# A change to a kernel

A Trainium2 kernel in raw Bass. Each change is traced through the code before it is run; then its result is given, and at the end why.

## The inputs

From the reference program:

~~~python
kernel_name = 'mk_rec_standalone_d1_rec_r8_d6fe87'
~~~

The reference program's inputs, by name, type and shape:

~~~text
r_dense_inputs: float32 [2048, 8]
r_sparse_inputs: int32 [2048, 3]
r_seq_inputs: int32 [2048, 40, 2]
r_item_inputs: int32 [2048, 2]
L0_rec_emb_sparse: float32 [3, 12500, 64]
L0_rec_emb_seq: float32 [2, 12500, 64]
L0_rec_att_W1: float32 [512, 80]
L0_rec_att_b1: float32 [80]
L0_rec_att_W2: float32 [80, 40]
L0_rec_att_b2: float32 [40]
L0_rec_att_Wf: float32 [40, 1]
L0_rec_att_bf: float32 [1]
L0_rec_bn_gamma: float32 [456]
L0_rec_bn_beta: float32 [456]
L0_rec_bn_mean: float32 [456]
L0_rec_bn_var: float32 [456]
L0_rec_ffn_W1: float32 [456, 80]
L0_rec_ffn_b1: float32 [80]
L0_rec_ffn_a1: float32 [80]
L0_rec_ffn_W2: float32 [80, 40]
L0_rec_ffn_b2: float32 [40]
L0_rec_ffn_a2: float32 [40]
L0_rec_out_W: float32 [40, 1]
L0_rec_out_b: float32 [1]
~~~

## The kernel

This version passes the check below.

~~~python
from contextlib import ExitStack
import concourse.bass as bass
from concourse import mybir
F32 = mybir.dt.float32
I32 = mybir.dt.int32
BF16 = mybir.dt.bfloat16
ALU = mybir.AluOpType
ACT = mybir.ActivationFunctionType
AX = mybir.AxisListType
P = 128
MASKED = -2.0 ** 32 + 1
BN_EPS = 0.001
def build(nc, dense, sparse, seq, item, emb_sparse, emb_seq, att_w1, att_b1, att_w2, att_b2, att_wf, att_bf,
          bn_gamma, bn_beta, bn_mean, bn_var, ffn_w1, ffn_b1, ffn_a1, ffn_w2, ffn_b2, ffn_a2, out_w, out_b, identity, out):
    ROWS, L, NB = seq.shape
    V, E = emb_seq.shape[1:]
    NS, ND = sparse.shape[1], dense.shape[1]
    D = NB * E
    A1, A2 = att_w2.shape
    H1, H2 = ffn_w2.shape
    TILES = ROWS // P
    PAIRS = TILES // 2
    G = 4
    GROUPS = L // G
    N = G * P
    SEQ, NX = L * NB, L * NB + NB
    W = 2 * P
    EARLY = 7
    UP = 64
    MP = 3
    LAST = GROUPS - 1
    SD = L - MP
    MC = MP * P
    MK = MP * NB
    VH = V // 2
    CH = -(-VH // P)
    FULL = VH // CH
    SHORT = VH - FULL * CH
    SPLITS = 3
    HOTS = 14
    PER = 6
    assert FULL == P - 1 and 0 < SHORT < CH and (2 * CH) % HOTS == 0 and (EARLY + 1) * PER < CH and V % 2 == 0 and MP == G - 1
    assert D == P and A2 <= UP and TILES % 2 == 0 and GROUPS % 2 == 0 and EARLY == 7 and GROUPS == 10
    key_rows = nc.dram_tensor("key_rows", (2, (TILES + 1) * MK, P), F32).ap()
    seq_table = emb_seq.rearrange("n v e -> (n v) e")
    sparse_table = emb_sparse.rearrange("n v e -> (n v) e")
    USER, ITEM, DENSE = (0, D), (D, D), (2 * D, ND)
    SPARSE_A, SPARSE_B = (2 * D + ND, 2 * E), (2 * D + ND + 2 * E, (NS - 2) * E)
    CHUNKS = [USER, ITEM, DENSE, SPARSE_A, SPARSE_B]
    ctx = ExitStack()
    with ctx:
        def sb(name, shape, dt=F32):
            return ctx.enter_context(nc.sbuf_tensor(name, shape, dt))
        def ps(name):
            return ctx.enter_context(nc.psum_tensor(name, [P, 512], F32))
        def sem(name):
            return ctx.enter_context(nc.semaphore(name))
        raw = sb("raw", [P, TILES + 1, NX], I32)
        raw_sparse = sb("raw_sparse", [P, TILES, NS], I32)
        idx_sparse = sb("idx_sparse", [P, TILES, NS], I32)
        wrap = sb("wrap", [P, NX])
        table_start = sb("table_start", [P, NX])
        idx = [sb(f"idx{h}", [P, NX], I32) for h in range(2)]
        masked = [sb(f"masked{h}", [P, L], I32) for h in range(2)]
        masked_logit = sb("masked_logit", [P, L])
        hist = sb("hist", [P, 2, L * D])
        stage = sb("stage", [P, 2, CH * E])
        split = [sb(f"split{n}", [P, CH, SPLITS, 2 * E], BF16) for n in range(NB)]
        hot = stage.rearrange("p s e -> p (s e)").bitcast(BF16)[:, 0:HOTS * NB * MC].rearrange("p (h c) -> p h c", h=HOTS)
        pool = stage.rearrange("p s e -> p (s e)")
        spare = HOTS * NB * MC // 2
        keys = [sb(f"keys{h}", [P, 2, NB * MC]) for h in range(2)]
        RB, RC = 3, NB * MC // 3
        rel = [sb(f"rel{h}", [P, RB, RC + 8], BF16) for h in range(2)]
        lane = sb("lane", [P, 1], I32)
        lane_key = sb("lane_key", [P, 1])
        upper = sb("upper", [P, 1])
        fold = sb("fold", [P, E])
        picked = sb("picked", [P, NB, MC])
        wrap_sparse = picked[:, 0, 0:TILES * NS].rearrange("p (t n) -> p t n", n=NS)
        items = sb("items", [P, 2, D])
        sparse_rows = sb("sparse_rows", [P, TILES, NS * E])
        dense_rows = sb("dense_rows", [P, TILES + 1, ND])
        dense_now = sb("dense_now", [P, 2, ND])
        ident = sb("ident", [P, P])
        w1_raw = sb("w1_raw", [P, 4, A1])
        w1_item = sb("w1_item", [P, A1])
        w1_hist = sb("w1_hist", [P, A1])
        w1_prod = w1_raw[:, 3, :]
        b1 = sb("b1", [A1, 1])
        w2 = sb("w2", [A1, UP])
        b2 = sb("b2", [P, 1])
        wf = sb("wf", [P, 2])
        bf = sb("bf", [P, 1])
        fw1 = sb("fw1", [P, len(CHUNKS), H1])
        fb1 = sb("fb1", [H1, 1])
        fa1 = sb("fa1", [H1, 1])
        fw2 = sb("fw2", [H1, H2])
        fb2 = sb("fb2", [H2, 1])
        fa2 = sb("fa2", [H2, 1])
        ow = sb("ow", [H2, 1])
        ob = sb("ob", [1, 1])
        bn = sb("bn", [P, 4, len(CHUNKS)])
        bn_x = sb("bn_x", [P, 3, len(CHUNKS)])
        std = sb("std", [P, len(CHUNKS)])
        eps = sb("eps", [P, 1])
        bn_scale = sb("bn_scale", [P, len(CHUNKS)])
        bn_shift = sb("bn_shift", [P, len(CHUNKS)])
        hist_t = sb("hist_t", [P, 2, N])
        prod_t = sb("prod_t", [P, 2, N])
        hidden1 = sb("hidden1", [A1, 2, N])
        hidden2 = pool[:, spare:spare + N // 2]
        KEYS = (TILES + 1) * MK
        early_use = prod_t.rearrange("p s n -> p (s n)")
        key_raw = early_use[:, 0:KEYS].rearrange("p (t m) -> p t m", m=MK)
        key_half = early_use[:, KEYS:3 * KEYS].rearrange("p (k m) -> p k m", k=2)
        key_t = early_use[0:KEYS, 3 * KEYS:3 * KEYS + 2 * P].rearrange("r (k b) -> r k b", k=2)
        item_t = sb("item_t", [P, P])
        item_part = sb("item_part", [A1, P])
        logit = sb("logit", [P, L])
        neg_max_early = sb("neg_max_early", [P, 1])
        neg_max_late = sb("neg_max_late", [P, 1])
        neg_max = sb("neg_max", [P, 1])
        weight = sb("weight", [P, L])
        total_early = sb("total_early", [P, 1])
        total_late = sb("total_late", [P, 1])
        rescale = sb("rescale", [P, 1])
        total = sb("total", [P, 1])
        inv_total = sb("inv_total", [P, 1])
        early_sum, odd_sum, user = (pool[:, spare + N // 2 + i * D:spare + N // 2 + (i + 1) * D] for i in range(3))
        x = [sb(f"x{h}", [P, 3, P]) for h in range(2)]
        part = sb("part", [H1, P + ROWS])
        x_sparse = pool[:, 0:2 * W].rearrange("p (k w) -> p k w", k=2)
        z1, n1, y1 = (pool[0:H1, (2 + i) * W:(3 + i) * W] for i in range(3))
        z2, n2, y2 = (pool[0:H2, (5 + i) * W:(6 + i) * W] for i in range(3))
        score = pool[0:1, 8 * W:8 * W + ROWS]
        assert 8 * W + ROWS <= spare and spare + N // 2 + 3 * D <= 2 * CH * E
        turned = [ps(f"turned{s}") for s in range(2)]
        pre1 = [ps(f"pre1{s}") for s in range(2)]
        mid = ps("mid")
        sums = ps("sums")
        grown = [ps(f"grown{n}") for n in range(NB)]
        pre2, logits = mid[:, 0:N // 2], mid[:, N // 2:N // 2 + L]
        even_acc, odd_acc = sums[:, 0:D], sums[:, D:2 * D]
        idx_loaded = sem("idx_loaded")
        idx_rest_loaded = sem("idx_rest_loaded")
        att_weights_loaded = sem("att_weights_loaded")
        ffn_weights_loaded = sem("ffn_weights_loaded")
        stored = sem("stored")
        padded = sem("padded")
        dense_ready = sem("dense_ready")
        ident_ready = sem("ident_ready")
        w1_ready = sem("w1_ready")
        bn_step = sem("bn_step")
        bn_ready = sem("bn_ready")
        std_ready = sem("std_ready")
        idx_ready = sem("idx_ready")
        idx_step = sem("idx_step")
        items_landed = [sem(f"items_landed{h}") for h in range(2)]
        sparse_landed = [sem(f"sparse_landed{p}") for p in range(PAIRS)]
        group_landed = [sem(f"group_landed{s}") for s in range(2)]
        eighth_landed = [sem(f"eighth_landed{h}") for h in range(2)]
        last_landed = [sem(f"last_landed{h}") for h in range(2)]
        lane_numbered = sem("lane_numbered")
        fold_ready = sem("fold_ready")
        group_ready = sem("group_ready")
        tile_consumed = sem("tile_consumed")
        group_turned = sem("group_turned")
        group_copied = sem("group_copied")
        product_ready = sem("product_ready")
        layer1_done = sem("layer1_done")
        item_added = sem("item_added")
        hidden1_ready = sem("hidden1_ready")
        layer2_done = sem("layer2_done")
        hidden2_ready = sem("hidden2_ready")
        item_turned = sem("item_turned")
        item_copied = sem("item_copied")
        item_part_done = sem("item_part_done")
        item_part_ready = sem("item_part_ready")
        logits_done = sem("logits_done")
        softmax_step = sem("softmax_step")
        early_logits_done = sem("early_logits_done")
        early_max_ready = sem("early_max_ready")
        early_weights_ready = sem("early_weights_ready")
        early_sum_step = sem("early_sum_step")
        max_ready = sem("max_ready")
        weights_ready = sem("weights_ready")
        merge_step = sem("merge_step")
        sum_step = sem("sum_step")
        user_step = sem("user_step")
        user_ready = sem("user_ready")
        sparse_idx_step = sem("sparse_idx_step")
        sparse_idx_ready = sem("sparse_idx_ready")
        stage_cleared = sem("stage_cleared")
        table_staged = [sem(f"table_staged{s}") for s in range(2)]
        high_ready = sem("high_ready")
        rest_ready = sem("rest_ready")
        middle_ready = sem("middle_ready")
        piece_ready = sem("piece_ready")
        key_step = sem("key_step")
        keys_ready = sem("keys_ready")
        keys_turned = sem("keys_turned")
        keys_copied = sem("keys_copied")
        keys_stored = sem("keys_stored")
        keys_landed = [sem(f"keys_landed{h}") for h in range(2)]
        lanes_ready = sem("lanes_ready")
        rel_ready = sem("rel_ready")
        rel_used = sem("rel_used")
        hot_ready = sem("hot_ready")
        hot_used = sem("hot_used")
        grown_done = sem("grown_done")
        picked_ready = sem("picked_ready")
        rows_turned = sem("rows_turned")
        rows_copied = sem("rows_copied")
        sparse_turned = sem("sparse_turned")
        sparse_copied = sem("sparse_copied")
        part_done = sem("part_done")
        part_ready = sem("part_ready")
        user_turned = sem("user_turned")
        user_copied = sem("user_copied")
        ffn1_done = sem("ffn1_done")
        z1_step = sem("z1_step")
        y1_ready = sem("y1_ready")
        ffn2_done = sem("ffn2_done")
        z2_ready = sem("z2_ready")
        n2_ready = sem("n2_ready")
        y2_ready = sem("y2_ready")
        score_done = sem("score_done")
        score_ready = sem("score_ready")
        def wait(eng, semaphore, count):
            eng.wait_ge(semaphore, count)
            eng.nop(nofuse=True)
        block = ctx.enter_context(nc.Block())
        @block.sync
        def _(sp):
            seq_t = seq.rearrange("(t p) l n -> p t (l n)", p=P)
            item_tiles = item.rearrange("(t p) n -> p t n", p=P)
            sparse_tiles = sparse.rearrange("(t p) n -> p t n", p=P)
            with nc.allow_non_contiguous_dma(reason="short index rows and vectors by partition"):
                sp.dma_start(raw[:, 0, 0:SEQ], seq_t[:, 0, :]).then_inc(idx_loaded, 16)
                sp.dma_start(raw[:, 0, SEQ:NX], item_tiles[:, 0, :]).then_inc(idx_loaded, 16)
                sp.dma_start(ident[:, :], identity).then_inc(ident_ready, 16)
                sp.dma_start(w1_raw[:, :, :], att_w1.rearrange("(c p) n -> p c n", p=P)).then_inc(att_weights_loaded, 16)
                sp.dma_start(b1[:, :], att_b1.rearrange("(p o) -> p o", o=1)).then_inc(att_weights_loaded, 16)
                sp.wait_ge(padded, 1)
                sp.dma_start(w2[:, 0:A2], att_w2).then_inc(att_weights_loaded, 16)
                for half in range(2):
                    rows = slice(UP * half, UP * half + A2)
                    sp.dma_start(b2[rows, :], att_b2.rearrange("(p o) -> p o", o=1)).then_inc(att_weights_loaded, 16)
                    sp.dma_start(wf[rows, half:half + 1], att_wf).then_inc(att_weights_loaded, 16)
                sp.dma_start(bf[:, :], att_bf.rearrange("(p o) -> p o", o=1).broadcast_to([P, 1]))\
                    .then_inc(att_weights_loaded, 16)
                sp.dma_start(raw[:, 1:TILES, 0:SEQ], seq_t[:, 1:TILES, :]).then_inc(idx_rest_loaded, 16)
                sp.dma_start(raw[:, 1:TILES, SEQ:NX], item_tiles[:, 1:TILES, :]).then_inc(idx_rest_loaded, 16)
                sp.dma_start(raw_sparse[:, :, :], sparse_tiles).then_inc(idx_rest_loaded, 16)
                sp.dma_start(dense_rows[:, 0:TILES, :], dense.rearrange("(t p) n -> p t n", p=P)).then_inc(ffn_weights_loaded, 16)
                for c, (first, k) in enumerate(CHUNKS):
                    sp.dma_start(fw1[0:k, c, :], ffn_w1[first:first + k, :]).then_inc(ffn_weights_loaded, 16)
                    for v, vector in enumerate((bn_gamma, bn_beta, bn_mean, bn_var)):
                        sp.dma_start(bn[0:k, v, c:c + 1], vector[first:first + k].rearrange("(p o) -> p o", o=1))\
                            .then_inc(ffn_weights_loaded, 16)
                for tile, vector in ((fb1, ffn_b1), (fa1, ffn_a1), (fb2, ffn_b2), (fa2, ffn_a2), (ob, out_b)):
                    sp.dma_start(tile[:, :], vector.rearrange("(p o) -> p o", o=1)).then_inc(ffn_weights_loaded, 16)
                sp.dma_start(fw2[:, :], ffn_w2).then_inc(ffn_weights_loaded, 16)
                sp.dma_start(ow[:, :], out_w).then_inc(ffn_weights_loaded, 16)
            def load_keys(half, tile):
                for kind in range(2):
                    rows = key_rows[kind, bass.ds(tile * MK, MK), :].rearrange("m b -> (m b)")
                    sp.dma_start(keys[half][:, kind, :], rows.unsqueeze(0).broadcast_to([P, MK * P]))\
                        .then_inc(keys_landed[half], 16)
            sp.wait_ge(keys_stored, 16)
            load_keys(0, 0)
            load_keys(1, 1)
            with sp.Fori(0, PAIRS - 1) as pair:
                for half in range(2):
                    sp.wait_ge(picked_ready, pair * 2 + (half + 1))
                    load_keys(half, pair * 2 + (half + 2))
            sp.wait_ge(picked_ready, TILES - 1)
            load_keys(0, TILES)
            sp.wait_ge(score_ready, PAIRS)
            sp.dma_start(out.rearrange("r o -> o r"), score[:, :]).then_inc(stored, 16)
            sp.wait_ge(stored, 16)
        ATT_LOADS = 16 * 8
        FFN_LOADS = 16 * (1 + 5 * len(CHUNKS) + 7)
        @block.gpsimd
        def _(gp):
            def gather(rows, table, index, landed):
                gp.indirect_dma_start(rows, None, table, bass.IndirectOffsetOnAxis(ap=index, axis=0)).then_inc(landed, 16)
            gp.iota(lane[:, :], [[0, 1]], base=0, channel_multiplier=1).then_inc(lane_numbered, 1)
            with gp.Fori(0, PAIRS) as pair:
                for half in range(2):
                    tile = pair * 2 + half
                    wait(gp, idx_ready, tile + 1)
                    wait(gp, tile_consumed, tile + 2)
                    for n in range(NB):
                        gather(items[:, half, n * E:(n + 1) * E], seq_table, idx[half][:, SEQ + n:SEQ + n + 1],
                               items_landed[half])
                    for g in range(GROUPS):
                        if g == LAST:
                            landed = last_landed[half]
                        elif g == LAST - 1:
                            landed = eighth_landed[half]
                        else:
                            landed = group_landed[g % 2]
                        for k in range(NB if g == LAST else G * NB):
                            if 0 < g < LAST and k == 6:
                                used = (LAST - 1) // 2
                                gp.wait_ge(group_landed[(g - 1) % 2], 16 * G * NB * (tile * used + (g - 1) // 2 + 1))
                                gp.nop(nofuse=True).then_inc(group_ready, 1)
                            c = g * G * NB + k
                            gather(hist[:, half, c * E:(c + 1) * E], seq_table, idx[half][:, c:c + 1], landed)
            gp.wait_ge(sparse_idx_ready, 1)
            for tile in range(TILES):
                for n in range(NS):
                    gather(sparse_rows[:, tile, n * E:(n + 1) * E], sparse_table, idx_sparse[:, tile, n:n + 1],
                           sparse_landed[tile // 2])
        @block.tensor
        def _(pe):
            pe.sem_inc(tile_consumed, 2)
            pe.wait_ge(ident_ready, 16)
            pe.wait_ge(att_weights_loaded, ATT_LOADS)
            pe.wait_ge(w1_ready, 1)
            pe.sem_inc(hot_used, HOTS)
            pe.wait_ge(keys_ready, 1)
            for kind in range(2):
                last = nc.tensor.transpose(grown[1][0:(TILES + 1) * MK, kind * P:(kind + 1) * P], key_half[:, kind, :],
                                           ident[:, :])
            last.then_inc(keys_turned, 1)
            pe.wait_ge(fold_ready, 1)
            pe.wait_ge(keys_copied, 1)
            def finish(done, half):
                pe.wait_ge(user_ready, done)
                nc.tensor.transpose(mid[:, 3 * P:4 * P], user[:, :], ident[:, :]).then_inc(user_turned, 1)
                pe.wait_ge(user_copied, done)
                pe.sem_inc(tile_consumed, 1)
                for c in (1, 2, 0):
                    k = CHUNKS[c][1]
                    last = nc.tensor.matmul(mid[0:H1, 0:P], fw1[0:k, c, :], x[half][0:k, c, :], start=(c == 1), stop=(c == 0))
                last.then_inc(part_done, 1)
            pe.wait_ge(piece_ready, 2 * NB)
            with pe.Fori(0, PAIRS) as pair:
                for half in range(2):
                    tile = pair * 2 + half
                    base = tile * GROUPS
                    def turn_group(g):
                        if g < LAST - 1:
                            pe.wait_ge(group_ready, tile * (LAST - 1) + (g + 1))
                        elif g == LAST - 1:
                            pe.wait_ge(eighth_landed[half], 16 * G * NB * (pair + 1))
                        else:
                            pe.wait_ge(last_landed[half], 16 * NB * (pair + 1))
                        for j in range(1 if g == LAST else G):
                            step = g * G + j
                            last = nc.tensor.transpose(turned[g % 2][:, j * P:(j + 1) * P],
                                                       hist[:, half, step * D:(step + 1) * D], ident[:, :])
                        if g == LAST:
                            pe.wait_ge(picked_ready, tile + 1)
                            for n in range(NB):
                                last = nc.tensor.matmul(turned[g % 2][n * E:(n + 1) * E, P:N], fold[:, :], picked[:, n, :],
                                                        start=True, stop=True)
                        last.then_inc(group_turned, 1)
                    def grow(first, end):
                        for c in range(first, end):
                            slot = (half * CH + c) % HOTS
                            pe.wait_ge(hot_ready, tile * CH + (c + 1))
                            for n in range(NB):
                                for k in range(SPLITS):
                                    last = nc.tensor.matmul(grown[n][:, 0:MC], split[n][:, c, k, :],
                                                            hot[:, slot, n * MC:(n + 1) * MC],
                                                            start=(c == 0 and k == 0), stop=(c == CH - 1 and k == SPLITS - 1))
                            last.then_inc(hot_used, 1)
                    def turn_rows():
                        for j in range(MP):
                            last = nc.tensor.transpose(grown[0][:, j * P:(j + 1) * P], hist_t[:, LAST % 2, (j + 1) * P:(j + 2) * P],
                                                       ident[:, :])
                        last.then_inc(rows_turned, 1)
                    def layer1(g):
                        pe.wait_ge(group_copied, base + (g + 1))
                        nc.tensor.matmul(pre1[g % 2][0:A1, :], w1_hist[:, :], hist_t[:, g % 2, :], start=True, stop=False)
                        pe.wait_ge(product_ready, base + (g + 1))
                        nc.tensor.matmul(pre1[g % 2][0:A1, :], w1_prod, prod_t[:, g % 2, :], start=False, stop=True)\
                            .then_inc(layer1_done, 1)
                    def layer2(g):
                        pe.wait_ge(hidden1_ready, base + (g + 1))
                        for k in range(2):
                            last = nc.tensor.matmul(pre2[UP * k:UP * (k + 1), :], w2[:, :],
                                                    hidden1[:, g % 2, k * N // 2:(k + 1) * N // 2], start=True, stop=True)
                        last.then_inc(layer2_done, 1)
                    def logits_of(g):
                        pe.wait_ge(hidden2_ready, base + (g + 1))
                        for j in range(2):
                            last = nc.tensor.matmul(logits[:, g * G + 2 * j:g * G + 2 * j + 2],
                                                    hidden2[:, j * P:(j + 1) * P], wf[:, :], start=True, stop=True)
                        return last
                    pe.wait_ge(rows_copied, tile + 1)
                    grow(0, PER)
                    pe.wait_ge(items_landed[half], 16 * NB * (pair + 1))
                    pe.wait_ge(dense_ready, tile + 1)
                    pe.wait_ge(softmax_step, tile * 4 + 1)
                    nc.tensor.transpose(mid[:, 0:P], items[:, half, :], ident[:, :])
                    nc.tensor.transpose(mid[0:ND, P:2 * P], dense_now[:, half, :], ident[:, :]).then_inc(item_turned, 1)
                    turn_group(0)
                    pe.wait_ge(item_copied, tile + 1)
                    nc.tensor.matmul(mid[0:A1, 0:P], w1_item[:, :], item_t[:, :], start=True, stop=True)\
                        .then_inc(item_part_done, 1)
                    for g in range(EARLY):
                        if g + 1 < EARLY:
                            turn_group(g + 1)
                        grow(g * PER + 6, g * PER + 8)
                        layer1(g)
                        grow(g * PER + 8, g * PER + 10)
                        if g == 0:
                            pe.wait_ge(item_part_ready, tile + 1)
                            finish(tile + 1, 1 - half)
                        if g >= 2:
                            logits_of(g - 2)
                        if g == 1:
                            pe.wait_ge(part_ready, tile + 1)
                        if g >= 1:
                            layer2(g - 1)
                        grow(g * PER + 10, g * PER + 12)
                    logits_of(EARLY - 2)
                    layer2(EARLY - 1)
                    logits_of(EARLY - 1).then_inc(early_logits_done, 1)
                    turn_group(EARLY)
                    grow((EARLY + 1) * PER, CH)
                    layer1(EARLY)
                    pe.wait_ge(softmax_step, tile * 4 + 3)
                    layer2(EARLY)
                    logits_of(EARLY)
                    turn_group(EARLY + 1)
                    layer1(EARLY + 1)
                    turn_group(EARLY + 2)
                    layer1(EARLY + 2)
                    turn_rows()
                    layer2(EARLY + 1)
                    logits_of(EARLY + 1)
                    layer2(EARLY + 2)
                    logits_of(EARLY + 2).then_inc(logits_done, 1)
            finish(TILES + 1, 1)
            pe.wait_ge(part_ready, TILES + 1)
            def turn_sparse(p):
                pe.wait_ge(sparse_landed[p], 2 * 16 * NS)
                for h in range(2):
                    rows = sparse_rows[:, 2 * p + h, :]
                    nc.tensor.transpose(turned[0][:, h * P:(h + 1) * P], rows[:, 0:2 * E], ident[:, :])
                    last = nc.tensor.transpose(turned[0][0:SPARSE_B[1], W + h * P:W + (h + 1) * P], rows[:, 2 * E:NS * E],
                                               ident[:, :])
                last.then_inc(sparse_turned, 1)
            def ffn1(p):
                pe.wait_ge(sparse_copied, p + 1)
                nc.tensor.matmul(pre1[0][0:H1, 0:W], fw1[:, 3, :], x_sparse[:, 0, :], start=True, stop=False)
                nc.tensor.matmul(pre1[0][0:H1, 0:W], fw1[0:SPARSE_B[1], 4, :], x_sparse[0:SPARSE_B[1], 1, :], start=False,
                                 stop=True).then_inc(ffn1_done, 1)
            def ffn2(p):
                pe.wait_ge(y1_ready, p + 1)
                nc.tensor.matmul(pre2[0:H2, 0:W], fw2[:, :], y1[:, :], start=True, stop=True).then_inc(ffn2_done, 1)
            def output(p):
                pe.wait_ge(y2_ready, p + 1)
                if p > 0:
                    pe.wait_ge(score_ready, p)
                nc.tensor.matmul(sums[0:1, 0:W], ow[:, :], y2[:, :], start=True, stop=True).then_inc(score_done, 1)
            for p in range(PAIRS):
                turn_sparse(p)
                if p > 0:
                    ffn2(p - 1)
                ffn1(p)
                if p > 0:
                    output(p - 1)
            ffn2(PAIRS - 1)
            output(PAIRS - 1)
        @block.scalar
        def _(act):
            act.sem_inc(rows_copied, 1)
            def load_piece(q):
                n, first, slot = q // 2, q % 2 * VH, q % 2
                body = emb_seq[n, first:first + FULL * CH, :].rearrange("(p c) e -> p (c e)", c=CH)
                tail = emb_seq[n, first + FULL * CH:first + VH, :].rearrange("c e -> (c e)").unsqueeze(0)
                act.dma_start(stage[0:112, slot, :], body[0:112, :]).then_inc(table_staged[slot], 16)
                act.dma_start(stage[112:FULL, slot, :], body[112:FULL, :]).then_inc(table_staged[slot], 16)
                act.dma_start(stage[FULL:P, slot, 0:SHORT * E], tail).then_inc(table_staged[slot], 16)
            def split_piece(q, k):
                n, h, slot = q // 2, q % 2, q % 2
                return nc.scalar.copy(split[n][:, :, k, h * E:(h + 1) * E], stage[:, slot, :].rearrange("p (c e) -> p c e", e=E))
            act.wait_ge(idx_loaded, 32)
            act.wait_ge(stage_cleared, 1)
            load_piece(0)
            load_piece(1)
            act.wait_ge(keys_turned, 1)
            nc.scalar.copy(key_t[:, :, :], grown[1][0:(TILES + 1) * MK, 0:2 * P].rearrange("r (k b) -> r k b", k=2))\
                .then_inc(keys_copied, 1)
            act.wait_ge(keys_copied, 1)
            act.dma_start(key_rows.rearrange("k r b -> r k b"), key_t[:, :, :]).then_inc(keys_stored, 16)
            for n in range(NB):
                for h in range(2):
                    act.wait_ge(table_staged[h], 48 * (n + 1))
                    split_piece(2 * n + h, 0).then_inc(high_ready, 1)
                for h in range(2):
                    act.wait_ge(rest_ready, 2 * n + h + 1)
                    split_piece(2 * n + h, 1).then_inc(middle_ready, 1)
                for h in range(2):
                    if n + 1 < NB:
                        act.wait_ge(piece_ready, 2 * n + h + 1)
                        load_piece(2 * (n + 1) + h)
            act.wait_ge(ffn_weights_loaded, FFN_LOADS)
            act.wait_ge(padded, 1)
            nc.scalar.activation(std[:, :], bn[:, 3, :], ACT.Sqrt, bias=eps[:, :]).then_inc(std_ready, 1)
            act.wait_ge(bn_ready, 1)
            def normalised(to, c, region):
                k = CHUNKS[c][1]
                return nc.scalar.activation(to, region, ACT.Identity, scale=bn_scale[0:k, c:c + 1],
                                            bias=bn_shift[0:k, c:c + 1])
            def relate(half):
                return nc.scalar.activation(rel[half][:, :, 0:RC], keys[half][:, 0, :].rearrange("p (a b) -> p a b", a=RB),
                                            ACT.Identity, bias=lane_key[:, :])
            def finish(done, half):
                act.wait_ge(user_turned, done)
                normalised(x[half][:, 0, :], 0, mid[:, 3 * P:4 * P]).then_inc(user_copied, 1)
                wait(act, part_done, done)
                return nc.scalar.activation(part[:, bass.ds((done - 1) * P, P)], mid[0:H1, 0:P], ACT.Identity, bias=fb1[:, :])
            act.wait_ge(lanes_ready, 1)
            act.wait_ge(keys_landed[0], 32)
            relate(0).then_inc(rel_ready, 1)
            with act.Fori(0, PAIRS) as pair:
                for half in range(2):
                    tile = pair * 2 + half
                    base = tile * GROUPS
                    def copy_group(g, slot):
                        act.wait_ge(group_turned, base + (g + 1))
                        nc.scalar.copy(hist_t[:, slot, :], turned[slot][:, :]).then_inc(group_copied, 1)
                    def sigmoid1(g, slot):
                        act.wait_ge(item_added, base + (g + 1))
                        nc.scalar.activation(hidden1[:, slot, :], pre1[slot][0:A1, :], ACT.Sigmoid).then_inc(hidden1_ready, 1)
                    def sigmoid2(g):
                        act.wait_ge(layer2_done, base + (g + 1))
                        nc.scalar.activation(hidden2[:, :], pre2[:, :], ACT.Sigmoid, bias=b2[:, :])\
                            .then_inc(hidden2_ready, 1)
                    act.wait_ge(item_turned, tile + 1)
                    nc.scalar.copy(item_t[:, :], mid[:, 0:P])
                    normalised(x[half][:, 1, :], 1, mid[:, 0:P])
                    normalised(x[half][0:ND, 2, :], 2, mid[0:ND, P:2 * P]).then_inc(item_copied, 1)
                    copy_group(0, 0)
                    act.wait_ge(item_part_done, tile + 1)
                    nc.scalar.activation(item_part[:, :], mid[0:A1, 0:P], ACT.Identity, bias=b1[:, :])\
                        .then_inc(item_part_ready, 1)
                    copy_group(1, 1)
                    finish(tile + 1, 1 - half).then_inc(part_ready, 1)
                    sigmoid1(0, 0)
                    copy_group(2, 0)
                    sigmoid1(1, 1)
                    for g in range(2, EARLY - 1):
                        sigmoid2(g - 2)
                        copy_group(g + 1, 1 - g % 2)
                        sigmoid1(g, g % 2)
                    act.wait_ge(keys_landed[1 - half], 32 * (pair + (1 + half)))
                    act.wait_ge(rel_used, tile + 1)
                    relate(1 - half).then_inc(rel_ready, 1)
                    sigmoid2(EARLY - 3)
                    sigmoid1(EARLY - 1, 0)
                    sigmoid2(EARLY - 2)
                    sigmoid2(EARLY - 1)
                    copy_group(EARLY, EARLY % 2)
                    act.preload_act_table(ACT.Exp)
                    act.wait_ge(early_max_ready, tile + 1)
                    nc.scalar.activation(weight[:, 0:EARLY * G], logit[:, 0:EARLY * G], ACT.Exp, bias=neg_max_early[:, :],
                                         accum_out=total_early[:, :]).then_inc(early_weights_ready, 1)
                    act.preload_act_table(ACT.Sigmoid)
                    sigmoid1(EARLY, 1)
                    sigmoid2(EARLY)
                    copy_group(EARLY + 1, 0)
                    sigmoid1(EARLY + 1, 0)
                    copy_group(EARLY + 2, 1)
                    sigmoid2(EARLY + 1)
                    sigmoid1(EARLY + 2, 1)
                    act.wait_ge(rows_turned, tile + 1)
                    nc.scalar.copy(hist[:, half, SD * D:L * D], grown[0][:, 0:MC]).then_inc(rows_copied, 1)
                    sigmoid2(EARLY + 2)
                    act.preload_act_table(ACT.Exp)
                    act.wait_ge(max_ready, tile + 1)
                    nc.scalar.activation(rescale[:, :], neg_max_early[:, :], ACT.Exp, bias=neg_max[:, :], scale=-1.0)
                    nc.scalar.activation(weight[:, EARLY * G:L], logit[:, EARLY * G:L], ACT.Exp, bias=neg_max[:, :],
                                         accum_out=total_late[:, :]).then_inc(weights_ready, 1)
                    act.preload_act_table(ACT.Sigmoid)
            finish(TILES + 1, 1).then_inc(part_ready, 1)
            def copy_sparse(p):
                act.wait_ge(sparse_turned, p + 1)
                k = SPARSE_B[1]
                normalised(x_sparse[:, 0, :], 3, turned[0][:, 0:W])
                normalised(x_sparse[0:k, 1, :], 4, turned[0][0:k, W:2 * W]).then_inc(sparse_copied, 1)
            def add_bias2(p):
                act.wait_ge(ffn2_done, p + 1)
                nc.scalar.activation(z2[:, :], pre2[0:H2, 0:W], ACT.Identity, bias=fb2[:, :]).then_inc(z2_ready, 1)
            def score_of(p):
                wait(act, score_done, p + 1)
                nc.scalar.activation(score[:, bass.ds(p * W, W)], sums[0:1, 0:W], ACT.Sigmoid, bias=ob[:, :])\
                    .then_inc(score_ready, 1)
            copy_sparse(0)
            with act.Fori(1, PAIRS) as p:
                copy_sparse(p)
                add_bias2(p - 1)
                score_of(p - 1)
            add_bias2(PAIRS - 1)
            score_of(PAIRS - 1)
        @block.vector
        def _(dve):
            dve.sem_inc(rel_used, 1)
            for slot in range(2):
                last = nc.vector.memset(stage[3 * P // 4:P, slot, SHORT * E:CH * E], 0.0)
            last.then_inc(stage_cleared, 1)
            nc.vector.memset(w2[:, :], 0.0)
            nc.vector.memset(b2[:, :], 0.0)
            nc.vector.memset(wf[:, :], 0.0)
            nc.vector.memset(bn[:, :, :], 1.0)
            nc.vector.memset(raw[:, TILES, :], 0)
            nc.vector.memset(dense_rows[:, TILES, :], 0.0)
            for h in range(2):
                nc.vector.memset(x[h][:, :, :], 0.0)
            dve.sem_inc(softmax_step, 2)
            nc.vector.memset(masked_logit[:, :], MASKED)
            nc.vector.memset(eps[:, :], BN_EPS)
            for n in range(NB):
                last = nc.vector.memset(table_start[:, n:NX:NB], float(n * V))
            last.then_inc(padded, 1)
            dve.wait_ge(padded, 1)
            def row_numbers(tile, half):
                before = tile * 3
                nc.vector.tensor_scalar(wrap[:, :], raw[:, tile, :], 0.0, float(V), ALU.is_lt, ALU.mult).then_inc(idx_step, 1)
                dve.wait_ge(idx_step, before + 1)
                nc.vector.tensor_tensor(wrap[:, :], wrap[:, :], raw[:, tile, :], ALU.add).then_inc(idx_step, 1)
                dve.wait_ge(idx_step, before + 2)
                nc.vector.tensor_scalar(wrap[:, :], wrap[:, :], 0.0, float(V - 1), ALU.max, ALU.min).then_inc(idx_step, 1)
                dve.wait_ge(idx_step, before + 3)
                nc.vector.tensor_tensor(idx[half][:, :], wrap[:, :], table_start[:, :], ALU.add).then_inc(idx_ready, 1)
                nc.vector.tensor_scalar(masked[half][:, :].rearrange("p (g j k) -> p g j k", j=2, k=2),
                                        raw[:, tile, 0:SEQ:NB].rearrange("p (g k j) -> p g j k", k=2, j=2),
                                        0.0, None, ALU.is_equal)
            dve.wait_ge(idx_loaded, 32)
            row_numbers(0, 0)
            dve.wait_ge(att_weights_loaded, ATT_LOADS)
            nc.vector.tensor_tensor(w1_item[:, :], w1_raw[:, 0, :], w1_raw[:, 2, :], ALU.add)
            nc.vector.tensor_tensor(w1_hist[:, :], w1_raw[:, 1, :], w1_raw[:, 2, :], ALU.subtract).then_inc(w1_ready, 1)
            dve.wait_ge(lane_numbered, 1)
            nc.vector.tensor_scalar(upper[:, :], lane[:, :], float(E), None, ALU.is_ge)
            nc.vector.tensor_scalar(lane_key[:, :], lane[:, :], -float(CH), None, ALU.mult).then_inc(lanes_ready, 1)
            dve.wait_ge(ident_ready, 16)
            nc.vector.tensor_tensor(fold[:, :], ident[:, 0:E], ident[:, E:2 * E], ALU.add).then_inc(fold_ready, 1)
            key_steps = [0]
            def key_done(instruction):
                key_steps[0] += 1
                instruction.then_inc(key_step, 1)
                dve.wait_ge(key_step, key_steps[0])
            chosen = raw[:, :, SD * NB:L * NB]
            upper_half, key = (key_half[:, k, :].rearrange("p (t n j) -> p t j n", n=NB, j=MP) for k in (1, 0))
            as_read = key_raw[:, :, :].rearrange("p t (j n) -> p t j n", n=NB)
            dve.wait_ge(idx_rest_loaded, 48)
            key_done(nc.vector.tensor_scalar(key_raw[:, :, :], chosen, 0.0, float(V), ALU.is_lt, ALU.mult))
            key_done(nc.vector.tensor_tensor(key_raw[:, :, :], key_raw[:, :, :], chosen, ALU.add))
            key_done(nc.vector.tensor_scalar(key_raw[:, :, :], key_raw[:, :, :], 0.0, float(V - 1), ALU.max, ALU.min))
            for t in range(TILES + 1):
                last = nc.vector.tensor_scalar(upper_half[:, t, :, :], as_read[:, t, :, :], float(VH), None, ALU.is_ge)
            key_done(last)
            for t in range(TILES + 1):
                last = nc.vector.scalar_tensor_tensor(key[:, t, :, :], upper_half[:, t, :, :], -float(VH), as_read[:, t, :, :],
                                                      ALU.mult, ALU.add)
            last.then_inc(keys_ready, 1)
            for n in range(NB):
                for h in range(2):
                    dve.wait_ge(high_ready, 2 * n + h + 1)
                    whole = stage[:, h, :].rearrange("p (c e) -> p c e", e=E)
                    nc.vector.tensor_tensor(whole, whole, split[n][:, :, 0, h * E:(h + 1) * E], ALU.subtract)\
                        .then_inc(rest_ready, 1)
                for h in range(2):
                    dve.wait_ge(middle_ready, 2 * n + h + 1)
                    whole = stage[:, h, :].rearrange("p (c e) -> p c e", e=E)
                    nc.vector.tensor_tensor(split[n][:, :, 2, h * E:(h + 1) * E], whole, split[n][:, :, 1, h * E:(h + 1) * E],
                                            ALU.subtract).then_inc(piece_ready, 1)
            v, r, t = (bn_x[:, i, :] for i in range(3))
            steps = [0]
            def settled(instruction):
                steps[0] += 1
                instruction.then_inc(bn_step, 1)
                dve.wait_ge(bn_step, steps[0])
            dve.wait_ge(ffn_weights_loaded, FFN_LOADS)
            settled(nc.vector.tensor_scalar(v, bn[:, 3, :], BN_EPS, None, ALU.add))
            dve.wait_ge(std_ready, 1)
            settled(nc.vector.reciprocal(r, std[:, :]))
            settled(nc.vector.tensor_tensor(t, r, r, ALU.mult))
            settled(nc.vector.tensor_tensor(t, t, v, ALU.mult))
            settled(nc.vector.tensor_scalar(t, t, -0.5, 1.5, ALU.mult, ALU.add))
            settled(nc.vector.tensor_tensor(r, r, t, ALU.mult))
            settled(nc.vector.tensor_tensor(bn_scale[:, :], bn[:, 0, :], r, ALU.mult))
            settled(nc.vector.tensor_tensor(t, bn[:, 2, :], bn_scale[:, :], ALU.mult))
            nc.vector.tensor_tensor(bn_shift[:, :], bn[:, 1, :], t, ALU.subtract).then_inc(bn_ready, 1)
            dve.wait_ge(idx_rest_loaded, 48)
            nc.vector.tensor_scalar(wrap_sparse[:, :, :], raw_sparse[:, :, :], 0.0, float(V), ALU.is_lt, ALU.mult)\
                .then_inc(sparse_idx_step, 1)
            dve.wait_ge(sparse_idx_step, 1)
            nc.vector.tensor_tensor(wrap_sparse[:, :, :], wrap_sparse[:, :, :], raw_sparse[:, :, :], ALU.add)\
                .then_inc(sparse_idx_step, 1)
            dve.wait_ge(sparse_idx_step, 2)
            nc.vector.tensor_scalar(wrap_sparse[:, :, :], wrap_sparse[:, :, :], 0.0, float(V - 1), ALU.max, ALU.min)\
                .then_inc(sparse_idx_step, 1)
            dve.wait_ge(sparse_idx_step, 3)
            for n in range(NS):
                last = nc.vector.tensor_scalar(idx_sparse[:, :, n], wrap_sparse[:, :, n], float(n * V), None, ALU.add)
            last.then_inc(sparse_idx_ready, 1)
            nc.vector.tensor_copy(dense_now[:, 0, :], dense_rows[:, 0, :]).then_inc(dense_ready, 1)
            def heat(tile, half, first, end):
                for c in range(first, end):
                    slot = (half * CH + c) % HOTS
                    dve.wait_ge(hot_used, tile * CH + (c + 1))
                    last = nc.vector.tensor_scalar(hot[:, slot, :], rel[half][:, :, 0:RC], float(c), None, ALU.is_equal)
                    last.then_inc(hot_ready, 1)
                if end == CH:
                    dve.wait_ge(hot_ready, tile * CH + CH)
                    dve.sem_inc(rel_used, 1)
            dve.wait_ge(rel_ready, 1)
            heat(0, 0, 0, 12)
            dve.sem_inc(user_ready, 1)
            with dve.Fori(0, PAIRS) as pair:
                for half in range(2):
                    tile = pair * 2 + half
                    base = tile * GROUPS
                    def product(g, slot):
                        dve.wait_ge(group_copied, base + (g + 1))
                        nc.vector.tensor_tensor(prod_t[:, slot, :].rearrange("p (l b) -> p l b", b=P),
                                                turned[slot][:, :].rearrange("p (l b) -> p l b", b=P),
                                                item_t[:, :].unsqueeze(1).broadcast_to([P, G, P]), ALU.mult)\
                            .then_inc(product_ready, 1)
                    def add_item(g, slot):
                        dve.wait_ge(layer1_done, base + (g + 1))
                        columns = pre1[slot][0:A1, :].rearrange("p (l b) -> p l b", b=P)
                        nc.vector.tensor_tensor(columns, columns, item_part[:, :].unsqueeze(1).broadcast_to([A1, G, P]),
                                                ALU.add).then_inc(item_added, 1)
                    def pick():
                        dve.wait_ge(hot_used, tile * CH + (CH + HOTS))
                        for n in range(NB):
                            last = nc.vector.scalar_tensor_tensor(picked[:, n, :], keys[half][:, 1, n * MC:(n + 1) * MC],
                                                                  upper[:, :], grown[n][:, 0:MC], ALU.is_equal, ALU.mult)
                        last.then_inc(picked_ready, 1)
                    row_numbers(tile + 1, 1 - half)
                    nc.vector.tensor_copy(dense_now[:, 1 - half, :], dense_rows[:, tile + 1, :]).then_inc(dense_ready, 1)
                    wait(dve, item_copied, tile + 1)
                    product(0, 0)
                    product(1, 1)
                    heat(tile, half, 12, 18)
                    wait(dve, item_part_ready, tile + 1)
                    add_item(0, 0)
                    product(2, 0)
                    heat(tile, half, 18, 21)
                    add_item(1, 1)
                    heat(tile, half, 21, 24)
                    for g in range(2, EARLY - 1):
                        product(g + 1, 1 - g % 2)
                        heat(tile, half, PER * g + 12, PER * g + 15)
                        add_item(g, g % 2)
                        heat(tile, half, PER * g + 15, PER * g + 18)
                    add_item(EARLY - 1, 0)
                    heat(tile, half, PER * EARLY + 6, CH)
                    def masked_logits(part, step_before):
                        nc.vector.tensor_scalar(logit[:, part], logits[:, part], bf[:, :], None, ALU.add).then_inc(softmax_step, 1)
                        wait(dve, softmax_step, step_before + 1)
                        nc.vector.copy_predicated(logit[:, part], masked[half][:, part], masked_logit[:, part])\
                            .then_inc(softmax_step, 1)
                        dve.wait_ge(softmax_step, step_before + 2)
                    before = tile * L
                    def add_group(g, begin=(None, None)):
                        for k in range(G):
                            row = hist[:, half, (g * G + k) * D:(g * G + k + 1) * D]
                            column = g * G + k // 2 + 2 * (k % 2)
                            by = weight[:, column:column + 1]
                            acc = odd_acc if k % 2 else even_acc
                            if k < 2 and begin[k] == "empty":
                                nc.vector.tensor_scalar(acc, row, by, None, ALU.mult).then_inc(sum_step, 1)
                            elif k < 2 and begin[k] == "early_sum":
                                nc.vector.scalar_tensor_tensor(acc, row, by, early_sum[:, :], ALU.mult, ALU.add)\
                                    .then_inc(sum_step, 1)
                            else:
                                dve.wait_ge(sum_step, before + (g * G + k - 1))
                                nc.vector.scalar_tensor_tensor(acc, row, by, acc, ALU.mult, ALU.add).then_inc(sum_step, 1)
                    early, late = slice(0, EARLY * G), slice(EARLY * G, L)
                    dve.wait_ge(early_logits_done, tile + 1)
                    masked_logits(early, tile * 4 + 2)
                    nc.vector.tensor_reduce(neg_max_early[:, :], logit[:, early], AX.X, ALU.max, negate=True)\
                        .then_inc(early_max_ready, 1)
                    product(EARLY, EARLY % 2)
                    wait(dve, early_weights_ready, tile + 1)
                    add_group(0, begin=("empty", "empty"))
                    add_group(1)
                    add_item(EARLY, EARLY % 2)
                    add_group(2)
                    pick()
                    add_group(3)
                    product(EARLY + 1, (EARLY + 1) % 2)
                    add_group(4)
                    add_group(5)
                    add_item(EARLY + 1, (EARLY + 1) % 2)
                    product(EARLY + 2, (EARLY + 2) % 2)
                    add_group(6)
                    dve.wait_ge(sum_step, before + EARLY * G)
                    nc.vector.tensor_copy(odd_sum[:, :], odd_acc).then_inc(early_sum_step, 1)
                    dve.wait_ge(early_sum_step, tile * 3 + 1)
                    nc.vector.tensor_tensor(early_sum[:, :], even_acc, odd_sum[:, :], ALU.add).then_inc(early_sum_step, 1)
                    add_item(EARLY + 2, (EARLY + 2) % 2)
                    dve.wait_ge(rel_ready, tile + 2)
                    heat(tile + 1, 1 - half, 0, 6)
                    dve.wait_ge(logits_done, tile + 1)
                    masked_logits(late, tile * 4 + 4)
                    nc.vector.tensor_reduce(neg_max_late[:, :], logit[:, late], AX.X, ALU.max, negate=True).then_inc(merge_step, 1)
                    dve.wait_ge(merge_step, tile * 2 + 1)
                    nc.vector.tensor_tensor(neg_max[:, :], neg_max_early[:, :], neg_max_late[:, :], ALU.min).then_inc(max_ready, 1)
                    heat(tile + 1, 1 - half, 6, 12)
                    wait(dve, weights_ready, tile + 1)
                    nc.vector.tensor_scalar(early_sum[:, :], early_sum[:, :], rescale[:, :], None, ALU.mult)\
                        .then_inc(early_sum_step, 1)
                    nc.vector.scalar_tensor_tensor(total[:, :], total_early[:, :], rescale[:, :], total_late[:, :],
                                                   ALU.mult, ALU.add).then_inc(merge_step, 1)
                    dve.wait_ge(early_sum_step, tile * 3 + 3)
                    add_group(EARLY, begin=("early_sum", "empty"))
                    dve.wait_ge(merge_step, tile * 2 + 2)
                    nc.vector.reciprocal(inv_total[:, :], total[:, :])
                    for g in range(EARLY + 1, LAST):
                        add_group(g)
                    dve.wait_ge(rows_copied, tile + 2)
                    add_group(LAST)
                    dve.wait_ge(sum_step, before + L)
                    nc.vector.tensor_scalar(odd_sum[:, :], odd_acc, inv_total[:, :], None, ALU.mult).then_inc(user_step, 1)
                    dve.wait_ge(user_step, tile + 1)
                    nc.vector.scalar_tensor_tensor(user[:, :], even_acc, inv_total[:, :], odd_sum[:, :], ALU.mult, ALU.add)\
                        .then_inc(user_ready, 1)
            def prelu1(p):
                dve.wait_ge(ffn1_done, p + 1)
                nc.vector.tensor_tensor(z1[:, :], pre1[0][0:H1, 0:W], part[:, bass.ds(p * W + P, W)], ALU.add).then_inc(z1_step, 1)
                dve.wait_ge(z1_step, 2 * p + 1)
                nc.vector.tensor_scalar(n1[:, :], z1[:, :], 0.0, fa1[:, :], ALU.min, ALU.mult).then_inc(z1_step, 1)
                dve.wait_ge(z1_step, 2 * p + 2)
                nc.vector.scalar_tensor_tensor(y1[:, :], z1[:, :], 0.0, n1[:, :], ALU.max, ALU.add).then_inc(y1_ready, 1)
            def prelu2(p):
                dve.wait_ge(z2_ready, p + 1)
                nc.vector.tensor_scalar(n2[:, :], z2[:, :], 0.0, fa2[:, :], ALU.min, ALU.mult).then_inc(n2_ready, 1)
                dve.wait_ge(n2_ready, p + 1)
                nc.vector.scalar_tensor_tensor(y2[:, :], z2[:, :], 0.0, n2[:, :], ALU.max, ALU.add).then_inc(y2_ready, 1)
            dve.wait_ge(part_ready, TILES + 1)
            prelu1(0)
            with dve.Fori(1, PAIRS) as p:
                prelu2(p - 1)
                prelu1(p)
            prelu2(PAIRS - 1)
INPUTS = ["r_dense_inputs", "r_sparse_inputs", "r_seq_inputs", "r_item_inputs", "L0_rec_emb_sparse", "L0_rec_emb_seq",
          "L0_rec_att_W1", "L0_rec_att_b1", "L0_rec_att_W2", "L0_rec_att_b2", "L0_rec_att_Wf", "L0_rec_att_bf",
          "L0_rec_bn_gamma", "L0_rec_bn_beta", "L0_rec_bn_mean", "L0_rec_bn_var", "L0_rec_ffn_W1", "L0_rec_ffn_b1",
          "L0_rec_ffn_a1", "L0_rec_ffn_W2", "L0_rec_ffn_b2", "L0_rec_ffn_a2", "L0_rec_out_W", "L0_rec_out_b"]
def kernel(**inputs):
    import numpy as _np
    import concourse.bacc as _bacc
    from concourse import mybir as _mybir
    from concourse.bass_utils import run_bass_kernel_spmd as _run
    nc = _bacc.Bacc("TRN2", target_bir_lowering=False, num_devices=1)
    arrays, args = {}, []
    for name in INPUTS:
        a = _np.ascontiguousarray(inputs[name])
        arrays[f"in_{name}_dram"] = a
        args.append(nc.dram_tensor(f"in_{name}_dram", a.shape, _mybir.dt.from_np(a.dtype), kind="ExternalInput").ap())
    arrays["identity_dram"] = _np.eye(128, dtype=_np.float32)
    args.append(nc.dram_tensor("identity_dram", (128, 128), _mybir.dt.float32, kind="ExternalInput").ap())
    rows = inputs["r_dense_inputs"].shape[0]
    args.append(nc.dram_tensor("out_0_dram", (rows, 1), _mybir.dt.float32, kind="ExternalOutput").ap())
    build(nc, *args)
    r = _run(nc, [arrays], core_ids=[0])
    return r.results[0]["out_0_dram"]
~~~

## The check

Each version is built for the chip and then run in the instruction-level simulator with its race detector on. The run must end, and the outputs must be finite and agree with the reference within bounds. A version can fail by a data race, a semaphore race, a deadlock, NaN or inf, wrong values, a read of memory that it has not written, or a refusal by the build. The simulator fills memory that was never written with NaN and refuses most reads of bytes that still belong to an earlier tile. The race detector takes semaphore waits and drains, with what follows from them, as order. Queue order serves between TensorE's matmuls and transposes, except in the row-tile case below; on another engine it does not order a compute instruction's write after an earlier compute instruction's read, whatever the distance. It also counts as data races, when nothing orders them, two engines on one PSUM bank and 32-partition quadrant, reads included; two matmuls from different row tiles of one tiling mode into one bank and quadrant; and two Pool instructions in which different Q7 cores both read or both write the same 16 partitions, the cores being counted from each operand's start partition. A wait on an engine's compute instruction covers its earlier compute instructions. Most reads of SBUF or PSUM bytes last written under another tensor's name are refused, padding included.

## Change 1, to the kernel above

~~~diff
--- before.py
+++ after.py
@@ -803,13 +803,12 @@
                     nc.vector.tensor_tensor(early_sum[:, :], even_acc, odd_sum[:, :], ALU.add).then_inc(early_sum_step, 1)
                     add_item(EARLY + 2, (EARLY + 2) % 2)
                     dve.wait_ge(rel_ready, tile + 2)
-                    heat(tile + 1, 1 - half, 0, 6)
+                    heat(tile + 1, 1 - half, 0, 12)
                     dve.wait_ge(logits_done, tile + 1)
                     masked_logits(late, tile * 4 + 4)
                     nc.vector.tensor_reduce(neg_max_late[:, :], logit[:, late], AX.X, ALU.max, negate=True).then_inc(merge_step, 1)
                     dve.wait_ge(merge_step, tile * 2 + 1)
                     nc.vector.tensor_tensor(neg_max[:, :], neg_max_early[:, :], neg_max_late[:, :], ALU.min).then_inc(max_ready, 1)
-                    heat(tile + 1, 1 - half, 6, 12)
                     wait(dve, weights_ready, tile + 1)
                     nc.vector.tensor_scalar(early_sum[:, :], early_sum[:, :], rescale[:, :], None, ALU.mult)\
                         .then_inc(early_sum_step, 1)
~~~

### Trace

1. The diff has two hunks, both in the vector engine's tile loop.
   - The first widens `heat(tile + 1, 1 - half, 0, 6)`, placed before the `logits_done` wait, to range 0 to 12. It touches `hot` slots, `rel[1 - half]`, `hot_used` and `hot_ready`.
   - The second removes `heat(tile + 1, 1 - half, 6, 12)` between the `max_ready` increment and `wait(dve, weights_ready, tile + 1)`. It touches the same objects.

2. Count of the calls. For tile 0 the preamble makes 0..12. In the loop come 12..18, 18..21, 21..24, then `PER * g + 12` to `PER * g + 18` for g = 2..5 (24..48), then `PER * EARLY + 6` = 48 to `CH`. The next tile's columns 0..12 follow, now in one call. Each column is made exactly once, in rising order, so `hot_ready` reaches the same totals in the same order. The asserted `(EARLY + 1) * PER < CH` gives CH > 48, so `end == CH` is false for 12 and `rel_used` gains nothing.

3. Can columns 6..11 block on `hot_used` before the `logits_done` wait, so that two engines wait on each other? Column c waits for `(tile+1) * CH + c + 1`. PE gave `sem_inc(hot_used, HOTS)`, 14, at the start, so c = 11 needs (tile+1)*CH + 12 - 14 = (tile+1)*CH - 2 finished steps: all but two of this tile's. Earlier in the same vector stream, `pick()` waits for `tile * CH + (CH + HOTS)`, which is (tile+1)*CH + 14. That exceeds the value for every c up to 11. The twelve waits are already met when reached, for tile 0, a middle tile and the last. No new wait on PE arises.

4. Is a slot overwritten while a matmul reads it? The slot is `((1 - half) * CH + c) % HOTS`. Since `(2 * CH) % HOTS == 0`, the slot sequence runs on without a break across tiles and pairs. The previous use of a slot is 14 steps earlier, and the `pick()` wait covers all of this tile's steps, whose `hot_used` increments sit on matmuls. The earlier vector write to that slot precedes the reading matmul through `hot_ready`. The order holds for both accesses.

5. Is `rel[1 - half]` ready six columns earlier than before? The line above the call is `dve.wait_ge(rel_ready, tile + 2)`. ACT issues `relate(1 - half)` with its increment in the middle of the same tile; the first `relate(0)` makes the count 1 and tile 0 makes it 2. The wait therefore covers that write for all twelve columns. The next write of that buffer comes two tiles later, behind `rel_used`, which rises only after the tile's last column and its `hot_ready` wait. That order is untouched.

6. Did the removed block carry an order for its neighbours? After `neg_max` the stream now reaches the `weights_ready` wait directly. ACT increments `weights_ready` after `act.wait_ge(max_ready, tile + 1)`, so that wait reaches back over the `neg_max` write and everything earlier on the vector engine, `early_sum` included. `rescale` and `total_late` come from ACT before that increment. The removed `hot_used` waits asked for less than `pick()` had already obtained, so no edge to PE disappears.

7. Does PE or ACT starve because vector work moved earlier? PE goes towards `logits_done` through `layer1(EARLY + 2)`, which needs `product(EARLY + 2)`, and through `sigmoid1(EARLY + 2)`, which needs `add_item(EARLY + 2)`. Both are issued before the widened call. Late logits arrive a little later to the softmax; only time changes.

8. The last tile calls `heat(TILES, 0, 0, 12)` and leaves twelve slots unread; `x_sparse`, `z1` and `score` lie over `hot` in `pool`. Could ACT's `copy_sparse` overlap those writes? PE's last `finish(TILES + 1, 1)` waits `user_ready`, incremented by the final vector instruction of the last tile, and ACT's `finish` follows through `user_turned`. The writes are now even further ahead of `user_ready`, and ACT's sparse writes come after. The unread slots were also made before the change and no later `wait` counts them.

9. Operands are the same as before: bf16 `rel` in SBUF to bf16 `hot` in SBUF, one source, float immediates. No PSUM bank is touched by the moved instructions, and no space grows.

10. The move alters only when six comparisons run. The riskiest new access is the write of slots for columns 6..11 before `logits_done`; it is closed by `dve.wait_ge(hot_used, tile * CH + (CH + HOTS))` in `pick()`, with `rel_ready` closing its read. No fault was found, so the forecast is a pass, perhaps with a changed run time.

Verdict before the run: it passes the check (chance of passing: 97 in 100).

### Result

The version passed the check. It also gave the right result on a Trainium2 chip.

## Why change 1 passed

A near version failed with a data race:

~~~text
RaceCondition: Single-core race (core 0)
WRITE(stage) without proper synchronization with prior op WRITE(stage) which is DVE instruction #2182, but this WRITE is only synchronized with DVE instructions through #2181.
Prior Instruction I-3779 : DVE TensorScalarPtr wait:S[hot_used]>=R[DVE_tmp_3776] out=[dt.bfloat16@stage_set:[[12544, 128], [1, 768]]] in=[dt.bfloat16@rel0_set:[[792, 128], [264, 3], [1, 256]], 0] op0=AluOpType.is_equal reverse0=False op1=AluOpType.bypass reverse1=False apply_transpose=False is_tensor_scalar_addr=False is_scalar_tensor_tensor=False is_tensor_tensor_scan=False negate_second_output=False  update:S[hot_ready]++1
[cut]
~~~

From that version to this one:

~~~diff
--- before.py
+++ after.py
@@ -803,4 +803,6 @@
                     nc.vector.tensor_tensor(early_sum[:, :], even_acc, odd_sum[:, :], ALU.add).then_inc(early_sum_step, 1)
                     add_item(EARLY + 2, (EARLY + 2) % 2)
+                    dve.wait_ge(rel_ready, tile + 2)
+                    heat(tile + 1, 1 - half, 0, 12)
                     dve.wait_ge(logits_done, tile + 1)
                     masked_logits(late, tile * 4 + 4)
@@ -826,6 +828,4 @@
                     nc.vector.scalar_tensor_tensor(user[:, :], even_acc, inv_total[:, :], odd_sum[:, :], ALU.mult, ALU.add)\
                         .then_inc(user_ready, 1)
-                    dve.wait_ge(rel_ready, tile + 2)
-                    heat(tile + 1, 1 - half, 0, 12)
             def prelu1(p):
                 dve.wait_ge(ffn1_done, p + 1)
~~~

The riskiest point is the last tile, where `heat(tile + 1, 1 - half, 0, 12)` runs for tile `TILES`. Its twelve slots are never read by a matmul, so no later `hot_used` wait covers them, and they lie in `stage`, whose bytes the tail reuses as `x_sparse`, `z1`, `score` and others.

What keeps it right is position: the call stands before the `user` instruction that carries `.then_inc(user_ready, 1)`. PE's `finish(TILES + 1, 1)` waits on that count, and ACT follows through `user_turned` and then `sparse_turned`. By the check's rule, a wait on an engine's compute instruction covers its earlier compute instructions.

The near version put the same call after that increment. Its message names `I-3779`, DVE #2182, a `hot` write of 768 bf16 into `stage` from `rel0`, and says the later write is synchronized only through #2181. Slot 0 and `rel0` fit the first column of the last tile's call, and #2181 is likely the `user` instruction. The second writer is cut; it is likely ACT's first sparse write. The change itself moves columns 6 to 11 earlier; both positions are before `user_ready`, and `pick()`'s `hot_used` wait and the `rel_ready` wait cover the inner hazards.

The trace in hindsight. The forecast was right. Step 8 decided it: it asks about `pool` over `hot` in the last tile and closes it with `user_ready`. Step 10 nevertheless named the write of columns 6 to 11 as the riskiest access, closed by `pick()`'s `hot_used` wait; that wait is sound, but the near run shows the tail reuse was the place that breaks.

Step 1, "The diff has two hunks", is false: one hunk header is printed, holding two edits. Step 8, "The writes are now even further ahead", is true only of columns 6 to 11; columns 0 to 5 keep their place. The counts in steps 2 to 4 hold: with `HOTS` 14, column 11 needs `(tile+1) * CH + 12`, below the `(tile+1) * CH + 14` of `pick()`. The pass settles the deadlock doubt of step 3 and the starvation doubt of step 7 for this run.

To carry over. When a loop's prefetch for the next tile is moved, follow the last trip's unread writes to whatever later reuses those bytes, and check that the writes stand before the increment on which that reuse waits.
